# Patch embedding, gated long convolutions and a top-two mixture of experts

A Trainium2 kernel in raw Bass, and a series of changes to it. Each change is traced through the code, then its result is given.

The kernel embeds image patches, runs a two-stage gated long-convolution mixer over 37 positions, and then applies one shared expert and the two chosen of eight experts to each token. Tokens lie in ten tiles of 128 rows, five for each half of the batch, and the routed rows fill 26 further tiles that are scattered to and gathered from DRAM. SP loads inputs, and loads expert weights through a three-slot `stage` ring; the scalar engine copies out of PSUM and makes the high halves of the weights; the vector engine does normalisation, taps, convolution lags and routing; the tensor engine does matmuls and transposes. Each engine runs its own instruction stream, and named semaphores order them. Within the vector engine, `link` adds 1 to `dve_c` and waits for the running total, so a dependent instruction starts after its predecessor has finished.

## The kernel

This version passes the check below. Parts that the changes do not touch are left out, as marked.

~~~python
from contextlib import ExitStack
import concourse.bass as bass
from concourse import mybir
ALU = mybir.AluOpType
ACT = mybir.ActivationFunctionType
F32 = mybir.dt.float32
F16 = mybir.dt.float16
I32 = mybir.dt.int32
AX = mybir.AxisListType
P = 128
B = 32
HB = 2
BH = B // HB
L = 37
LT = P // BH
TH = -(-L // LT)
LP = TH * LT
TILES = HB * TH
COLS = LP * BH
REAL = L * BH
PD = 768
FC = PD // P
D = 192
DT = D - P
ORDER = 2
PE_LAGS = (5, 11)
CB = REAL // 2
E = 8
I = 768
IC = I // P
EPS = 1e-5
LIMIT = 10.0
SILU_LIMIT = 9.999546021312975
SPLIT = COLS // 2
TOPK = 2
NX = E + 1
HI = I // 2
ROUTED = (TOPK * B * L + E * (P - 1)) // P
NT = TILES + ROUTED
GROUP = 8
GROUPS = (ROUTED - 2) // GROUP
assert TILES % 2 == 0 and ROUTED == GROUP * GROUPS + 2
ROW = 4 * P
XW = ROW // 2 + 1
SLOT = 6 * I + 2 * IC * D
W2_AT = 6 * I
CHUNKS = 3
CHUNK = 2 * I
RING = 3
KEPT = 7
TURNED = 4
C_BLIN, C_TAP, C_CONVB, C_ALPHA, C_WINB, C_BMAT = 0, 3, 12, 15, 16, 17
NCH = C_BMAT + ORDER
T_REAL, T_DOWN = 0, TILES
T_FULL, T_TILE = T_DOWN + TILES * E, T_DOWN + TILES * E + TILES
T_ID = T_TILE + ROUTED
T_PAD = T_ID + TILES
NTAB = T_PAD + ROUTED
def build(nc, xtok, pos, ident, steps, w_in, g1, b1, rows, cls, wlin_m, wlin_t, chan_m, chan_t,
          hp_m, hp_t, wout_m, wout_t, gate_m, gate_t, gate_b, tables, upper, w1, w3, w2, out):
    with ExitStack() as ctx:
        def sb(name, shape, dt=F32):
            return ctx.enter_context(nc.sbuf_tensor(name, shape, dt))
        def sem(name):
            return ctx.enter_context(nc.semaphore(name))
        ps = ctx.enter_context(nc.psum_tensor("ps", [P, 8, 512], F32))
        ps_tok = ps[:, 0:6, :].rearrange("p (a b) (h n) -> p a (b h) n", a=HB, h=2)
        ps_flat = ps[:, :, :].rearrange("p b n -> p (b n)")
        def psum16(bank, n):
            return ps[:, bank, 0:n // 2].bitcast(F16)
# ... lines 71 to 96 left out
        hp = [sb("hp_m_sb", [P, ORDER, L]), sb("hp_t_sb", [P, ORDER, L])]
        habs = [sb("habs_m", [P, ORDER, L]), sb("habs_t", [P, ORDER, L])]
        win = [sb("win_m", [P, L]), sb("win_t", [P, L])]
        hrec = sb("hrec", [P, ORDER, L])
        h0 = [sb("h0_m", [P, ORDER]), sb("h0_t", [P, ORDER])]
        step_sb = sb("step_sb", [P, L])
        gate = [sb("gate_m_sb", [P, E]), sb("gate_t_sb", [P, E])]
        gateb_sb = sb("gateb_sb", [P, E])
        stat = sb("stat", [P, TILES, 2, 6])
        mv = sb("mv", [P, TILES, 2])
        std = sb("std", [P, TILES])
        rstd = sb("rstd", [P, TILES])
        h_tok = sb("h_tok", [P, TILES, D])
# ... lines 110 to 129 left out
        LATE = 3
# ... lines 131 to 144 left out
        BLANK_IN = NX - LATE - 2
# ... lines 146 to 153 left out
        POS_AT = FC * (2 * D + P)
# ... lines 155 to 172 left out
        hhl = take(2, 2, HI, dtype=F16)
        hT = take(2, 2, 2 * HI, dtype=F16)
        ybuf = take(2, D)
        x_rows = nc.dram_tensor("x_rows", [ROUTED * P, XW], F32).ap()
        y_rows = nc.dram_tensor("y_rows", [(TOPK * TILES + ROUTED) * P, D], F32).ap()
        names = """s_small s_front s_out ones_set dve_c act_c pool_c wg_ready win_exp hw_ready habs_ready hsum_ready
            xf_turned xf_copied shift_ps shift_set wc_ready cols_ready emb_ready emb_read var_ready std_ready utok_ready uT_ready u_ready zps_ready z_copied
            tap2_ready taps_done xT_ready exp_done rec_ready soft_ready sT_ready s_copied v_ready
            wout_ready o_ready gate_ps gexp gln gsq g1s g2s g3s pos_ready nmx_ready
            blank_set at_copied rows_cleared stats_done xhi_ready xlo_ready m_ready pre_ready pre_copied slots_ready place_ready s_scatter
            hi_split lo_split x_turned x_copied up_done silu_done clip_done h_ready hi_done lo_done h_turned ha_copied
            hb_copied down_done y_copied summed id16_set diag_ready v_base conv_ready s_turned h0_ready""".split()
        S = {n: sem(n) for n in names}
        (s_small, s_front, s_out, ones_set, dve_c, act_c, pool_c, wg_ready, win_exp, hw_ready, habs_ready, hsum_ready,
         xf_turned, xf_copied, shift_ps, shift_set, wc_ready, cols_ready, emb_ready, emb_read, var_ready, std_ready, utok_ready, uT_ready, u_ready, zps_ready, z_copied,
         tap2_ready, taps_done, xT_ready, exp_done, rec_ready, soft_ready, sT_ready, s_copied, v_ready,
         wout_ready, o_ready, gate_ps, gexp, gln, gsq, g1s, g2s, g3s, pos_ready, nmx_ready,
         blank_set, at_copied, rows_cleared, stats_done, xhi_ready, xlo_ready, m_ready, pre_ready, pre_copied, slots_ready, place_ready, s_scatter,
         hi_split, lo_split, x_turned, x_copied, up_done, silu_done, clip_done, h_ready, hi_done, lo_done, h_turned, ha_copied,
         hb_copied, down_done, y_copied, summed, id16_set, diag_ready, v_base, conv_ready, s_turned, h0_ready) = S.values()
        s_x = [sem(f"s_x{j}") for j in range(KEPT)]
# ... lines 194 to 204 left out
        NSMALL = 16 * len(small)
        NFRONT = 16 * len(later)
        N_DMAS = (3, 3, 1)
        EARLY = (NX - LATE) * CHUNKS
        def half(hb):
            return slice(64 * hb, 64 * hb + 64)
        def weights(e, q):
            at = e * SLOT + (q * 3 * I if q < 2 else W2_AT)
            n = 3 if q < 2 else 2
            w = I if q < 2 else IC * D
            return w16[:, at:at + n * w].rearrange("p (a n) -> p a n", a=n)
        def loaded(eng, c):
            eng.wait_ge(s_w[c % RING], 16 * sum(N_DMAS[k % 3] for k in range(c + 1) if k % RING == c % RING))
        def at_least(eng, s, value):
            if not isinstance(value, int) or value > 0:
                eng.wait_ge(s, value)
        def load_chunk(eng, c):
# ... lines 222 to 226 left out
            if q < 2:
                eng.dma_start(stage[:, r, 0:I], src[e, 0:P, :]).then_inc(s_w[r], 16)
                for hb in range(HB):
                    eng.dma_start(stage[half(hb), r, I:2 * I], src[e, P:D, :]).then_inc(s_w[r], 16)
            else:
                eng.dma_start(stage[:, r, 0:IC * D].rearrange("p (c n) -> p c n", c=IC),
                             src[e].rearrange("(c p) n -> p c n", p=P)).then_inc(s_w[r], 16)
        @block.sync
        def _(sp):
            for dst, src in small:
                sp.dma_start(dst, src).then_inc(s_small, 16)
            for t in range(TILES):
                if t >= KEPT:
                    sp.wait_ge(stats_done, t - KEPT + 1)
                    sp.wait_ge(xf_turned, 2 * (t - KEPT + 1))
                sp.dma_start(xt[:, t % KEPT, :], xtok[t]).then_inc(s_x[t % KEPT], 16)
            for dst, src in later:
                sp.dma_start(dst, src).then_inc(s_front, 16)
            for c in range(RING):
                load_chunk(sp, c)
            for c in range(RING, NX * CHUNKS):
                load_chunk(sp, c)
                if c == RING:
                    sp.wait_ge(blank_set, 2)
                    sp.dma_start(x_rows.rearrange("(s p) n -> p s n", p=P), blank).then_inc(rows_cleared, 16)
            sp.wait_ge(s_scatter, 16 * TILES * TOPK)
            def load_x(s, par):
                sp.dma_start(xs_words[:, par, :], x_rows[bass.ts(s - TILES, P), :]).then_inc(s_xs[par], 16)
            def tiles(s0, n):
                for i in range(n):
                    sp.wait_ge(at_copied, s0 + i - TILES + 1)
                    load_x(s0 + i + 2, i % 2)
            load_x(TILES, 0)
            load_x(TILES + 1, 1)
            tiles(TILES, GROUP)
            with sp.Fori(1, GROUPS) as q:
                tiles(q * GROUP + TILES, GROUP)
            for par in range(2):
                sp.wait_ge(s_y[par], 8 * ROUTED)
            for t in range(TILES):
                n = min(LT, L - (t % TH) * LT) * BH
                sp.dma_start(gathered[0:n, t, :, :],
                             y_rows[0:TOPK * TILES * P, :].rearrange("(k t p) n -> p t k n", k=TOPK, t=TILES)[0:n, t, :, :]).then_inc(s_gather[t], 16)
            for hb in range(HB):
                for j in range(TH):
                    n = min(LT, L - j * LT)
                    sp.wait_ge(summed, hb * TH + j + 1)
                    sp.dma_start(out[hb * BH:(hb + 1) * BH, j * LT:j * LT + n, :].rearrange("b l e -> l b e"),
                                 h_tok[0:n * BH, hb * TH + j, :]).then_inc(s_out, 16)
            sp.wait_ge(s_out, 16 * TILES)
# ... lines 277 to 279 left out
            def link(ins):
                chain[0] += 1
                ins.then_inc(pool_c, 1)
                pool.wait_ge(pool_c, chain[0])
# ... lines 284 to 312 left out
            def scatter(k, t):
                n = min(LT, L - (t % TH) * LT) * BH
                pool.indirect_dma_start(x_rows, bass.IndirectOffsetOnAxis(slot_i[0:n, k, t:t + 1], 0),
                                        xr_words[0:n, t, :], None).then_inc(s_scatter, 16)
# ... lines 317 to 337 left out
            def store_y(i):
                pool.wait_ge(y_copied, TILES + i + 1)
                pool.wait_ge(at_copied, i + 1)
                pool.indirect_dma_start(y_rows, bass.IndirectOffsetOnAxis(y_at[:, i % 4, :], 0), ybuf[:, i % 2, :], None).then_inc(s_y[i % 2], 16)
# ... lines 342 to 348 left out
        def _(act):
            chain = [0]
            def link(ins):
                chain[0] += 1
                ins.then_inc(act_c, 1)
                act.wait_ge(act_c, chain[0])
# ... lines 355 to 358 left out
            def split_high(n):
                for c in range(done[0], done[0] + n):
                    e, q = divmod(c, CHUNKS)
                    r = c % RING
                    loaded(act, c)
                    if c == BLANK_IN * CHUNKS:
                        act.wait_ge(rows_cleared, 16)
                    w = weights(e, q)
                    if q < 2:
                        act.activation(w[:, 0:3:2, :], stage[:, r, :].rearrange("p (a n) -> p a n", a=2), ACT.Copy).then_inc(hi_split, 1)
                    else:
                        act.activation(w[:, 0, :], stage[:, r, 0:IC * D], ACT.Copy).then_inc(hi_split, 1)
                done[0] += n
# ... lines 372 to 374 left out
            def sqrt(n, halves=range(HB)):
                for hb in halves:
                    act.wait_ge(var_ready, 2 * n + hb + 1)
                    act.activation(std[:, hb * TH:(hb + 1) * TH], std[:, hb * TH:(hb + 1) * TH], ACT.Sqrt).then_inc(std_ready, 1)
# ... lines 379 to 394 left out
            sqrt(1)
            act.wait_ge(emb_ready, TILES)
            act.wait_ge(shift_ps, 1)
            diagonals(1)
            sqrt(2)
            split_high(1)
            def copy_uT(n, m, t):
                for hb in range(HB):
                    act.wait_ge(uT_ready, 2 * n + hb + 1)
                    act.activation(m[:, hb, :], ps_flat[:, hb * 2048:hb * 2048 + COLS], ACT.Copy).then_inc(u_ready, 1)
                    act.activation(t[half(hb), 0, :], ps_flat[half(hb), hb * 2048 + 1024:hb * 2048 + 1024 + COLS], ACT.Copy).then_inc(u_ready, 1)
            copy_uT(0, u[0], u[1])
            k = 0
            for n, (part, dst) in enumerate(((0, x[0]), (1, x[1]), (2, v))):
# ... lines 409 to 413 left out
                for m in range(2):
                    for hb in range(HB if m == 0 else 1):
                        for s in range(2):
                            act.wait_ge(zps_ready, k + 1)
                            act.activation(z[m][:, hb, s * SPLIT:(s + 1) * SPLIT], ps[:, 5 + k % 3, 0:SPLIT], ACT.Identity,
                                           bias=chan[m][:, C_BLIN + part:C_BLIN + part + 1]).then_inc(z_copied, 1)
                            k += 1
                act.wait_ge(z_copied, k)
                for m in range(2):
                    act.activation(dst[m][:, :, :], z[m][:, :, :], ACT.Identity, bias=chan[m][:, C_CONVB + part:C_CONVB + part + 1],
                                   scale=chan[m][:, C_TAP + 3 * part + 2:C_TAP + 3 * part + 3]).then_inc(tap2_ready, 1)
            def exps(i):
                act.wait_ge(nmx_ready, i + 1)
                for t in range(TILES):
                    act.activation(x_tok[i][:, t, :], ps_tok[:, t // TH, t % TH, 0:D], ACT.Exp, bias=mx[:, i, t:t + 1],
                                   accum_out=sums[:, i, t:t + 1]).then_inc(exp_done, 1)
            def scale_rows(i):
                act.wait_ge(rec_ready, i + 1)
                for t in range(TILES):
                    act.activation(x_tok[i][:, t, :], x_tok[i][:, t, :], ACT.Copy, scale=sums[:, i, t:t + 1]).then_inc(soft_ready, 1)
            def copy_back(i):
                for r in range(4):
                    act.wait_ge(s_turned, 4 * i + r + 1)
                    to = soft[i][0][:, r, :] if r < 2 else soft[i][1][half(r - 2), 0, :]
                    src = ps_flat[:, 3072:3072 + COLS] if r < 2 else ps_flat[half(r - 2), 3072:3072 + COLS]
                    act.activation(to, src, ACT.Copy).then_inc(s_copied, 1)
            exps(0)
            split_high(2)
            scale_rows(0)
            exps(1)
            copy_back(0)
            split_high(1)
            scale_rows(1)
            copy_back(1)
            split_high((NX - LATE) * CHUNKS - done[0] - 1)
            split_high(1)
            sqrt(3)
            for hb in range(HB):
                ts = slice(hb * TH, (hb + 1) * TH)
                act.wait_ge(utok_ready, TILES + (hb + 1) * TH)
                act.activation(xr[:, ts, 0:P], u_tok[:, ts, 0:P], ACT.Copy).then_inc(xhi_ready, 1)
                for r in range(2):
                    ins = act.activation(xr[:, ts, P + r * DT:P + (r + 1) * DT], u_tok[:, ts, P:D], ACT.Copy)
                    if r:
                        ins.then_inc(xhi_ready, 1)
            copy_uT(1, u[0], u[1])
            def silu(s, hh):
                k = 2 * s + hh
                act.wait_ge(up_done, k + 1)
                at_least(act, h_ready, k - 1)
                act.activation(sg[:, hh, :], ps[:, hh, 0:HI], ACT.Silu).then_inc(silu_done, 1)
            def high(s, hh):
                k = 2 * s + hh
                act.wait_ge(h_ready, k + 1)
                at_least(act, h_turned, k - 1)
                act.activation(hhl[:, hh, 0, :], hid[:, hh, :], ACT.Copy).then_inc(hi_done, 1)
            def copy_x(s, par):
                act.wait_ge(x_turned, s + 1)
                at_least(act, up_done, 2 * s - 2)
                act.activation(xT[:, par, :, :].rearrange("p a n -> p (a n)"), psum16(6, ROW), ACT.Copy).then_inc(x_copied, 1)
            def copy_hb(s, par):
                act.wait_ge(h_turned, 2 * s + 2)
                at_least(act, down_done, s - 1)
                act.activation(hT[:, par, 1, :], psum16(5, 2 * HI), ACT.Copy).then_inc(hb_copied, 1)
            def tiles(s0, n, last=False):
                for i in range(n):
                    s, par = s0 + i, i % 2
                    silu(s, 0)
                    copy_hb(s - 1, 1 - par)
                    high(s, 0)
                    silu(s, 1)
                    if not (last and i == n - 1):
                        copy_x(s + 1, 1 - par)
                    high(s, 1)
# ... lines 488 to 494 left out
            for s in range(TILES):
                silu(s, 0)
                if s > 0:
                    copy_hb(s - 1, 1 - s % 2)
                high(s, 0)
                silu(s, 1)
                copy_x(s + 1, 1 - s % 2)
                high(s, 1)
                if s < 4:
                    split_high(2)
                elif done[0] < NX * CHUNKS:
                    split_high(1)
            with act.Fori(0, GROUPS) as q:
                tiles(q * GROUP + TILES, GROUP)
            tiles(NT - 2, 2, last=True)
            copy_hb(NT - 1, 1)
        @block.vector
        def _(dve):
            chain = [0]
            def link(ins):
                chain[0] += 1
                ins.then_inc(dve_c, 1)
                dve.wait_ge(dve_c, chain[0])
            def patch_stats(t):
                dve.wait_ge(s_x[t % KEPT], 16 * (t // KEPT + 1))
                for k in range(2):
                    link(dve.bn_stats(stat[:, t, k, :], xt[:, t % KEPT, k * PD // 2:(k + 1) * PD // 2]))
                dve.bn_aggr(mv[:, t, :], stat[:, t, :, :]).then_inc(stats_done, 1)
                dve.wait_ge(stats_done, t + 1)
            def variances(hb):
                ts = slice(hb * TH, (hb + 1) * TH)
                dve.tensor_scalar(std[:, ts], mv[:, ts, 1], EPS, None, ALU.add).then_inc(var_ready, 1)
            def norm_stats(src, hb):
                for t in range(hb * TH, (hb + 1) * TH):
                    link(dve.bn_stats(stat[:, t, 0, :], src[:, t, :]))
                    link(dve.bn_aggr(mv[:, t, :], stat[:, t, 0:1, :]))
                variances(hb)
            def norm_scale(hb, n):
                t0 = hb * TH
                dve.wait_ge(std_ready, 2 * n + hb + 1)
                link(dve.reciprocal(rstd[:, t0:t0 + TH], std[:, t0:t0 + TH]))
            dve.wait_ge(s_small, NSMALL)
            dve.wait_ge(ones_set, 1)
            for c in range(FC):
                dve.tensor_scalar(wg_sb[:, c, :], w_sb[:, c, :], g1_sb[:, c:c + 1], None, ALU.mult).then_inc(wg_ready, 1)
                dve.tensor_scalar(b1_wide[:, c, :], ones[:, :], b1_sb[:, c:c + 1], None, ALU.mult).then_inc(wg_ready, 1)
            dve.wait_ge(win_exp, 2)
            for k in range(2):
                link(dve.tensor_scalar(win[k][:, :], win[k][:, :], chan[k][:, C_WINB:C_WINB + 1], None, ALU.add))
                dve.tensor_tensor(hp[k][:, :, :], hp[k][:, :, :], win[k][:, :].rearrange("p (a n) -> p a n", a=1).to_broadcast([P, ORDER, L]),
                                  ALU.mult).then_inc(hw_ready, 1)
            patch_stats(0)
            dve.wait_ge(cols_ready, 1)
            dve.scalar_tensor_tensor(out=wg_sb, in0=ps[:, 5, 0:D].rearrange("p (a n) -> p a n", a=1).to_broadcast([P, FC, D]),
                                     scalar=-1.0 / PD, in1=wg_sb, op0=ALU.mult, op1=ALU.add).then_inc(wc_ready, 1)
            for t in range(1, TH):
                patch_stats(t)
            variances(0)
            dve.wait_ge(hsum_ready, 1)
            link(dve.reciprocal(hrec[:, :, :], ps[:, 4, 256:256 + ORDER * L].rearrange("p (o l) -> p o l", o=ORDER)))
            dve.tensor_tensor(shift[:, :], ps[:, 4, 0:D], rows_sb[:, 0, :], ALU.add).then_inc(shift_set, 1)
            dve.wait_ge(shift_set, 1)
            for k in range(2):
                link(dve.tensor_tensor(hp[k][:, :, :], hp[k][:, :, :], hrec[:, :, :], ALU.mult))
                dve.tensor_tensor(h0[k][:, :], hp[k][:, :, 0], chan[k][:, C_BMAT:C_BMAT + ORDER], ALU.add).then_inc(h0_ready, 1)
            for t in range(TH, TILES):
                patch_stats(t)
            variances(1)
            for hb in range(HB):
# ... lines 564 to 566 left out
                for t in range(t0, t0 + TH):
                    dve.wait_ge(emb_ready, t0 + min((t - t0) // 2 * 2 + 2, TH))
                    dve.scalar_tensor_tensor(out=u_tok[:, t, :], in0=ps_tok[:, t // TH, t % TH, 0:D], scalar=rstd[:, t:t + 1],
                                             in1=shift[:, :], op0=ALU.mult, op1=ALU.add).then_inc(emb_read, 1)
                dve.wait_ge(emb_read, t0 + TH)
                norm_stats(u_tok, hb)
            for hb in range(HB):
                t0 = hb * TH
                ts = slice(t0, t0 + TH)
                norm_scale(hb, 1)
                for t in range(t0, t0 + TH):
                    link(dve.tensor_scalar(h_tok[:, t, :], u_tok[:, t, :], mv[:, t, 0:1], rstd[:, t:t + 1], ALU.subtract, ALU.mult))
                link(dve.tensor_tensor(h_tok[:, ts, :], h_tok[:, ts, :], rows_sb[:, 1:2, :].to_broadcast([P, TH, D]), ALU.mult))
                dve.wait_ge(pos_ready, 1)
                link(dve.tensor_tensor(h_tok[:, ts, :], h_tok[:, ts, :], pos_sb[:, :, :], ALU.add))
                link(dve.tensor_copy(h_tok[0:BH, t0, :], cls_sb[:, :]))
                norm_stats(h_tok, hb)
            for hb in range(HB):
                t0 = hb * TH
                ts = slice(t0, t0 + TH)
                norm_scale(hb, 2)
                for t in range(t0, t0 + TH):
                    dve.tensor_scalar(u_tok[:, t, :], h_tok[:, t, :], mv[:, t, 0:1], rstd[:, t:t + 1], ALU.subtract, ALU.mult).then_inc(utok_ready, 1)
                dve.wait_ge(utok_ready, t0 + TH)
                link(dve.tensor_tensor(h_tok[:, ts, :], h_tok[:, ts, :], rows_sb[:, 3:4, :].to_broadcast([P, TH, D]), ALU.add))
            def row_max(i):
                dve.wait_ge(xT_ready, i + 1)
                link(dve.tensor_reduce(mx[:, i, :].rearrange("p (h t) -> p h t", h=HB), ps_tok[:, :, 0:TH, 0:D], AX.X, ALU.max))
                dve.tensor_scalar(mx[:, i, :], mx[:, i, :], -1.0, None, ALU.mult).then_inc(nmx_ready, 1)
            def row_scale(i):
                dve.wait_ge(exp_done, TILES * (i + 1))
                dve.reciprocal(sums[:, i, :], sums[:, i, :]).then_inc(rec_ready, 1)
            for n, (part, dst) in enumerate(((0, x[0]), (1, x[1]), (2, v))):
                dve.wait_ge(tap2_ready, 2 * n + 2)
                z = zs[n % 2]
                for m in range(2):
                    for back in (1, 2):
                        o = back * BH
                        tap = chan[m][:, C_TAP + 3 * part + 2 - back:C_TAP + 3 * part + 3 - back]
                        ins = dve.scalar_tensor_tensor(out=dst[m][:, :, o:], in0=z[m][:, :, 0:COLS - o], scalar=tap,
                                                       in1=dst[m][:, :, o:], op0=ALU.mult, op1=ALU.add)
                        if back == 1:
                            link(ins)
                        else:
                            ins.then_inc(taps_done, 1)
                dve.wait_ge(taps_done, 2 * n + 2)
                if part == 1:
                    row_max(0)
                if part == 2:
                    for m in range(2):
                        dve.tensor_tensor(v[m][:, :, :], v[m][:, :, :], u[m][:, :, :], ALU.add).then_inc(v_base, 1)
            dve.wait_ge(v_base, 2)
            between = {PE_LAGS[0] + 4: lambda: row_scale(0), PE_LAGS[0] + 8: lambda: row_max(1),
                       PE_LAGS[0] + 13: lambda: row_scale(1)}
            for i in range(ORDER):
                first = PE_LAGS[i]
                for m in range(2):
                    link(dve.memset(y[m][:, :, 0:first * BH], 0.0))
                for j in range(first, L):
                    o = j * BH
                    if i == 0 and j in between:
                        between[j]()
                    for m in range(2):
                        if j == first:
                            link(dve.tensor_scalar(y[m][:, :, o:REAL], v[m][:, :, 0:REAL - o], hp[m][:, i, j:j + 1], None, ALU.mult))
                        else:
                            link(dve.scalar_tensor_tensor(out=y[m][:, :, o:REAL], in0=v[m][:, :, 0:REAL - o], scalar=hp[m][:, i, j:j + 1],
                                                          in1=y[m][:, :, o:REAL], op0=ALU.mult, op1=ALU.add))
                dve.wait_ge(conv_ready, i + 1)
                dve.wait_ge(s_copied, 4 * (i + 1))
                for m in range(2):
                    n = HB if m == 0 else 1
                    both = y[m][:, :, 0:REAL].rearrange("p h (b c) -> p h b c", b=2)
                    link(dve.tensor_tensor(both, both, ps[:, 4 * m:4 * m + 2 * n, 0:CB].rearrange("p (h b) c -> p h b c", h=n), ALU.add))
                    link(dve.tensor_tensor(y[m][:, :, 0:REAL], y[m][:, :, 0:REAL], soft[i][m][:, :, 0:REAL], ALU.mult))
                    dve.tensor_tensor(v[m][:, :, 0:REAL], v[m][:, :, 0:REAL], y[m][:, :, 0:REAL], ALU.add).then_inc(v_ready, 1)
                dve.wait_ge(v_ready, 2 * (i + 1))
            for hb in range(HB):
                t0 = hb * TH
                ts = slice(t0, t0 + TH)
                dve.wait_ge(o_ready, (hb + 1) * TH)
                link(dve.tensor_tensor(h_tok[:, ts, :], h_tok[:, ts, :], ps_tok[:, hb, 0:TH, 0:D], ALU.add))
                norm_stats(h_tok, hb)
            for hb in range(HB):
                t0 = hb * TH
                norm_scale(hb, 3)
                for t in range(t0, t0 + TH):
                    dve.tensor_scalar(u_tok[:, t, :], h_tok[:, t, :], mv[:, t, 0:1], rstd[:, t:t + 1], ALU.subtract, ALU.mult).then_inc(utok_ready, 1)
            for hb in range(HB):
                ts = slice(hb * TH, (hb + 1) * TH)
                dve.wait_ge(xhi_ready, 2 * (hb + 1))
                dve.tensor_tensor(xr[:, ts, 2 * P:3 * P], u_tok[:, ts, 0:P], xr[:, ts, 0:P], ALU.subtract).then_inc(xlo_ready, 1)
                for r in range(2):
                    ins = dve.tensor_tensor(xr[:, ts, 3 * P + r * DT:3 * P + (r + 1) * DT], u_tok[:, ts, P:D],
                                            xr[:, ts, P:P + DT], ALU.subtract)
                    if r:
                        ins.then_inc(xlo_ready, 1)
            dve.wait_ge(gate_ps, 1)
            G = gs
            link(dve.tensor_copy(G[:, 6, :].rearrange("p (h n) -> p h n", h=HB), ps[:, 4:6, 0:TH * E]))
            link(dve.tensor_scalar(G[:, 7, :], G[:, 6, :], -1.0, None, ALU.mult))
            dve.tensor_tensor(G[:, 0, :], G[:, 6, :], G[:, 7, :], ALU.max).then_inc(g1s, 1)
            dve.wait_ge(gexp, 1)
            dve.tensor_scalar(G[:, 2, :], G[:, 1, :], 1.0, None, ALU.add).then_inc(g2s, 1)
            dve.wait_ge(g2s, 1)
            link(dve.tensor_scalar(G[:, 8, :], G[:, 2, :], 1.0, None, ALU.subtract))
# ... lines 673 to 680 left out
            def v3(k):
                return G[:, k, :].rearrange("p (t e) -> p t e", e=E)
            def over(k):
                return gr[:, k, :].rearrange("p (t a) -> p t a", a=1).to_broadcast([P, TILES, E])
# ... lines 685 to 695 left out
            def chosen():
                real = tab[:, T_REAL:T_REAL + TILES].rearrange("p (t a) -> p t a", a=1).to_broadcast([P, TILES, E])
                for k in range(TOPK):
                    link(dve.tensor_tensor(v3(10 + k), v3(10 + k), real, ALU.mult))
                dve.tensor_tensor(G[:, 12, :], G[:, 10, :], G[:, 11, :], ALU.add).then_inc(m_ready, 1)
            def copy_counts():
                dve.wait_ge(pre_ready, 1)
                dve.tensor_copy(counts[:, :, :], ps[:, 7, 0:2 * TILES * E].rearrange("p (k n) -> p k n", k=2)).then_inc(pre_copied, 1)
                dve.wait_ge(pre_copied, 1)
            def sum_counts():
                link(dve.memset(run[:, 0, :], 0.0))
                for t in range(TILES):
                    link(dve.tensor_tensor(run[:, t + 1, :], run[:, t, :], counts[:, 1, t * E:(t + 1) * E], ALU.add))
# ... lines 709 to 741 left out
            def clip(s, hh):
                dve.wait_ge(up_done, 2 * s + hh + 1)
                dve.tensor_scalar(uc[:, hh, :], ps[:, 2 + hh, 0:HI], LIMIT, -LIMIT, ALU.min, ALU.max).then_inc(clip_done, 1)
            def hidden(s, hh):
                k = 2 * s + hh
                dve.wait_ge(silu_done, k + 1)
                dve.wait_ge(clip_done, k + 1)
                at_least(dve, lo_done, k - 1)
                dve.scalar_tensor_tensor(out=hid[:, hh, :], in0=sg[:, hh, :], scalar=SILU_LIMIT, in1=uc[:, hh, :],
                                         op0=ALU.min, op1=ALU.mult).then_inc(h_ready, 1)
            def low(s, hh):
                k = 2 * s + hh
                dve.wait_ge(hi_done, k + 1)
                dve.tensor_tensor(hhl[:, hh, 1, :], hid[:, hh, :], hhl[:, hh, 0, :], ALU.subtract).then_inc(lo_done, 1)
            def copy_ha(s, par):
                dve.wait_ge(h_turned, 2 * s + 1)
                at_least(dve, down_done, s - 1)
                dve.tensor_copy(hT[:, par, 0, :], psum16(4, 2 * HI)).then_inc(ha_copied, 1)
            def add_y(s):
                dve.wait_ge(down_done, s + 1)
                dve.tensor_tensor(h_tok[:, s, :], h_tok[:, s, :], ps[:, 7, 0:D], ALU.add).then_inc(y_copied, 1)
            def copy_y(s, par, n_stored):
                dve.wait_ge(down_done, s + 1)
                at_least(dve, s_y[par], n_stored)
                dve.tensor_copy(ybuf[:, par, :], ps[:, 7, 0:D]).then_inc(y_copied, 1)
            def activate(s, hh):
                clip(s, hh)
                hidden(s, hh)
                low(s, hh)
            router = {(0, 0): lambda: largest(0), (0, 1): lambda: (largest(1), chosen()), (1, 0): lambda: (copy_counts(), sum_counts()),
                      (1, 1): lambda: (first_tiles(), token_slots()), (3, 1): tile_places, (4, 1): token_weights}
            for s in range(TILES):
                for hh in range(2):
# ... lines 775 to 779 left out
                    if (s, hh) in router:
                        router[s, hh]()
            def tiles(s0, n, stored=None):
                for i in range(n):
                    s, par = s0 + i, i % 2
                    activate(s, 0)
                    activate(s, 1)
                    if stored is None and i == 0:
                        add_y(s - 1)
                    else:
                        copy_y(s - 1, 1 - par, 16 * ((i - 1) // 2 + (0 if stored is None else stored)))
                    copy_ha(s, par)
            tiles(TILES, GROUP)
            with dve.Fori(1, GROUPS) as q:
                tiles(q * GROUP + TILES, GROUP, stored=q * (GROUP // 2))
            tiles(NT - 2, 2, stored=(ROUTED - 2) // 2)
            copy_y(NT - 1, 1, 16 * (ROUTED // 2 - 1))
            for t in range(TILES):
                n = min(LT, L - (t % TH) * LT) * BH
                dve.wait_ge(s_gather[t], 16)
                for k in range(TOPK):
                    ins = dve.scalar_tensor_tensor(out=h_tok[0:n, t, :], in0=gathered[0:n, t, k, :], scalar=wk[0:n, k, t:t + 1],
                                                   in1=h_tok[0:n, t, :], op0=ALU.mult, op1=ALU.add)
                    if k == TOPK - 1:
                        ins.then_inc(summed, 1)
                    else:
                        link(ins)
        @block.tensor
        def _(pe):
            def mm(o, lhsT, rhs, first, last):
                return pe.matmul(o, lhsT, rhs, start=first, stop=last, skip_group_check=True)
            pe.wait_ge(s_small, NSMALL)
            pe.wait_ge(ones_set, 1)
            pe.wait_ge(wg_ready, 2 * FC)
            for c in range(FC):
                last = mm(ps[:, 5, 0:D], ones[:, :], wg_sb[:, c, :], c == 0, c == FC - 1)
            last.then_inc(cols_ready, 1)
            for c in range(FC):
                last = mm(ps[:, 4, 0:D], b1_wide[:, c, :], w_sb[:, c, :], c == 0, c == FC - 1)
            last.then_inc(shift_ps, 1)
            pe.wait_ge(habs_ready, 2)
            mm(ps[:, 4, 256:256 + ORDER * L], ones[:, :], habs[0][:, :, :].rearrange("p o l -> p (o l)"), True, False)
            mm(ps[:, 4, 256:256 + ORDER * L], ones[0:64, :], habs[1][0:64, :, :].rearrange("p o l -> p (o l)"), False, True).then_inc(hsum_ready, 1)
            def turn_patches(t):
                pe.wait_ge(s_x[t % KEPT], 16 * (t // KEPT + 1))
                for h in range(2):
                    at_least(pe, xf_copied, 2 * t + h - 1)
                    for i in range(FC // 2):
                        c = h * FC // 2 + i
                        last = pe.transpose(ps[:, 6 + h, i * P:(i + 1) * P], xt[:, t % KEPT, c * P:(c + 1) * P], id_sb[:, :])
                    last.then_inc(xf_turned, 1)
            def embed(t):
                pe.wait_ge(xf_copied, 2 * t + 2)
                for c in range(FC):
                    last = mm(ps_tok[:, t // TH, t % TH, 0:D], xf[:, t % TURNED, c, :], wg_sb[:, c, :], c == 0, c == FC - 1)
                last.then_inc(emb_ready, 1)
            turn_patches(0)
            pe.wait_ge(wc_ready, 1)
            for t in range(1, TILES):
                turn_patches(t)
                if t - 1 == TH:
                    pe.wait_ge(shift_set, 1)
                embed(t - 1)
            embed(TILES - 1)
            pe.wait_ge(emb_ready, TILES)
            def transpose_tail(hb, o, t, src=u_tok):
                if hb == 0:
                    return pe.transpose(ps_flat[0:DT, o:o + P], src[:, t, P:D], id_sb[:, :])
                return pe.transpose(ps_flat[:, o:o + P], src[:, t, D - P:D], id_sb[:, :])
            def transpose_u(n):
                for hb in range(HB):
                    for j in range(TH):
                        t = hb * TH + j
                        pe.wait_ge(utok_ready, n * TILES + t + 1)
                        o = hb * 2048 + j * P
                        pe.transpose(ps_flat[:, o:o + P], u_tok[:, t, 0:P], id_sb[:, :])
                        last = transpose_tail(hb, o + 1024, t)
                    last.then_inc(uT_ready, 1)
            pe.wait_ge(s_front, NFRONT)
            pe.wait_ge(emb_read, TILES)
# ... lines 860 to 901 left out
            def long_conv(i):
                pe.wait_ge(diag_ready, 2 * sum(PE_LAGS[0:i + 1]))
                for a in range(3):
                    m, hb = divmod(a, HB)
# ... lines 906 to 914 left out
            pe.wait_ge(taps_done, 2)
            pe.wait_ge(z_copied, k)
            to_tokens(0)
            pe.wait_ge(taps_done, 4)
# ... lines 919 to 929 left out
            for t in range(TILES):
                hb, j = divmod(t, TH)
                cs = slice(j * P, (j + 1) * P)
                mm(ps_tok[:, t // TH, t % TH, 0:D], v[0][:, hb, cs], wout[0][:, :], True, False)
                mm(ps_tok[:, t // TH, t % TH, 0:D], v[1][half(hb), 0, cs], wout[1][half(hb), :], False, True).then_inc(o_ready, 1)
            pe.wait_ge(var_ready, 8)
            transpose_u(1)
            pe.wait_ge(u_ready, 8)
            for t in range(TILES):
                hb, j = divmod(t, TH)
                cs = slice(j * P, (j + 1) * P)
                mm(ps[:, 4 + hb, j * E:(j + 1) * E], u[0][:, hb, cs], gate[0][:, :], True, False)
                last = mm(ps[:, 4 + hb, j * E:(j + 1) * E], u[1][half(hb), 0, cs], gate[1][half(hb), :], False, True)
            last.then_inc(gate_ps, 1)
            def count():
                pe.wait_ge(m_ready, 1)
                n8 = TILES * E
                mm(ps[:, 7, 0:n8], upper_sb[:, :], gs[:, 12, :], True, True)
                mm(ps[:, 7, n8:2 * n8], ones[:, :], gs[:, 12, :], True, True).then_inc(pre_ready, 1)
            def turn_x(s, rows):
                at_least(pe, x_copied, s)
                for a in range(4):
                    last = pe.transpose(psum16(6, ROW)[:, a * P:(a + 1) * P], rows[:, a * P:(a + 1) * P], id16[:, :])
                last.then_inc(x_turned, 1)
            def up(s, par, hh, place):
                pe.wait_ge(x_copied, s + 1)
                at_least(pe, h_ready, 2 * s + hh - 1)
                for n in range(2):
                    for i, (a, b) in enumerate(((0, 0), (0, 1), (2, 0), (1, 2), (3, 2))):
                        at = place + (n * 3 * I + b * I + hh * HI)
                        last = mm(ps[:, 2 * n + hh, 0:HI], xT[:, par, a, :], w16[:, bass.ds(at, HI)], i == 0, i == 4)
                last.then_inc(up_done, 1)
# ... lines 962 to 980 left out
            def place_of(s):
                return pe.value_load(place_i[0:1, bass.ds(s - TILES, 1)], min_val=0, max_val=E * SLOT)
            def turn_loaded(s, par, n):
                pe.wait_ge(s_xs[par], n)
                turn_x(s, xs[:, par, :])
            def turn_shared(s):
                pe.wait_ge(xlo_ready, 2 * (s // TH + 1))
                turn_x(s, xr[:, s, :])
            pe.wait_ge(id16_set, 1)
            turn_shared(0)
            pe.wait_ge(lo_split, CHUNKS)
            for s in range(TILES):
                up(s, s % 2, 0, 0)
                if s > 0:
                    turn_h(s - 1, 1)
                if s == 1:
                    count()
# ... lines 998 to 1007 left out
            pe.wait_ge(place_ready, 1)
            pe.wait_ge(lo_split, NX * CHUNKS)
            def tiles(s0, n, loads, first=False, last=False):
                here = place_of(s0)
                before = 0 if first else place_of(s0 - 1)
                for i in range(n):
                    s, par = s0 + i, i % 2
                    up(s, par, 0, here)
                    turn_h(s - 1, 1)
                    up(s, par, 1, here)
                    if not (last and i == n - 1):
                        turn_loaded(s + 1, 1 - par, 16 * (loads + (i + 1) // 2))
                    down(s - 1, 1 - par, before)
                    before = here
                    if i + 1 < n:
                        here = place_of(s + 1)
                    turn_h(s, 0)
# ... lines 1025 to 1030 left out
def kernel(**inputs):
# ... lines 1032 to 1036 left out
    def tiles(m):
        n = m.shape[2]
        padded = np.zeros((HB, LP, BH, n), f32)
        padded[:, :m.shape[1]] = m.reshape(HB, BH, m.shape[1], n).transpose(0, 2, 1, 3)
        return padded.reshape(TILES, P, n)
    def wide(row):
        return np.ascontiguousarray(np.broadcast_to(row, (P,) + row.shape))
    def split(m):
        return np.ascontiguousarray(m[:P]), np.concatenate([m[P:], m[P:]])
    patches = a["x"].reshape(B, 3, 6, 16, 6, 16).transpose(0, 2, 4, 3, 5, 1).reshape(B, 36, PD)
# ... lines 1047 to 1063 left out
        "cls": np.broadcast_to(a["L0_tok_cls_token"], (BH, D)),
    }
    ins["wlin_m"], ins["wlin_t"] = split(a["L0_attn_W_lin"].T)
    ins["chan_m"], ins["chan_t"] = split(chan)
    ins["hp_m"], ins["hp_t"] = split(a["L0_attn_h_param"].transpose(1, 0, 2)[:, :, :L])
    ins["wout_m"], ins["wout_t"] = split(a["L0_attn_W_out"].T)
    ins["gate_m"], ins["gate_t"] = split(a["L0_ffn_gate_w"])
    ins["gate_b"] = wide(a["L0_ffn_gate_bias"])
    table = np.zeros((P, NTAB), f32)
    where = np.arange(P)[:, None] // BH + LT * (np.arange(TILES)[None, :] % TH)
    table[:, T_REAL:T_REAL + TILES] = where < L
    table[:, T_DOWN:T_FULL] = np.tile(np.arange(E, 0, -1), TILES)
    table[:, T_FULL:T_TILE] = P * np.arange(TILES)
# ... lines 1077 to 1084 left out
    for name, m in ins.items():
        arrays["in_" + name] = np.ascontiguousarray(m)
        args.append(nc.dram_tensor("in_" + name, m.shape, F32, kind="ExternalInput").ap())
    args.append(nc.dram_tensor("out_0", (B, L, D), F32, kind="ExternalOutput").ap())
# ... lines 1089 to 1092 left out
~~~

## The check

Each version is built for the chip and then run in the instruction-level simulator with its race detector on. The run must end, and the outputs must be finite and agree with the reference within bounds. A version can fail by a data race (a PSUM bank conflict among them), a semaphore race, a deadlock, NaN or inf, wrong values, a read of memory that it has not written, or a refusal by the build. The simulator fills memory that was never written with NaN and refuses most reads of bytes that still belong to an earlier tile.

## Change 1, to the kernel above

This one passes the check and is taken as given; a later change starts from it.

~~~diff
--- before.py
+++ after.py
@@ -176,7 +176,7 @@
         x_rows = nc.dram_tensor("x_rows", [ROUTED * P, XW], F32).ap()
         y_rows = nc.dram_tensor("y_rows", [(TOPK * TILES + ROUTED) * P, D], F32).ap()
         names = """s_small s_front s_out ones_set dve_c act_c pool_c wg_ready win_exp hw_ready habs_ready hsum_ready
-            xf_turned xf_copied shift_ps shift_set wc_ready cols_ready emb_ready emb_read var_ready std_ready utok_ready uT_ready u_ready zps_ready z_copied
+            xf_turned xf_copied shift_ps shift_set wc_ready first_added cols_ready emb_ready emb_read var_ready std_ready utok_ready uT_ready u_ready zps_ready z_copied
             tap2_ready taps_done xT_ready exp_done rec_ready soft_ready sT_ready s_copied v_ready
             wout_ready o_ready gate_ps gexp gln gsq g1s g2s g3s pos_ready nmx_ready
             blank_set at_copied rows_cleared stats_done xhi_ready xlo_ready m_ready pre_ready pre_copied slots_ready place_ready s_scatter
@@ -184,7 +184,7 @@
             hb_copied down_done y_copied summed id16_set diag_ready v_base conv_ready s_turned h0_ready""".split()
         S = {n: sem(n) for n in names}
         (s_small, s_front, s_out, ones_set, dve_c, act_c, pool_c, wg_ready, win_exp, hw_ready, habs_ready, hsum_ready,
-         xf_turned, xf_copied, shift_ps, shift_set, wc_ready, cols_ready, emb_ready, emb_read, var_ready, std_ready, utok_ready, uT_ready, u_ready, zps_ready, z_copied,
+         xf_turned, xf_copied, shift_ps, shift_set, wc_ready, first_added, cols_ready, emb_ready, emb_read, var_ready, std_ready, utok_ready, uT_ready, u_ready, zps_ready, z_copied,
          tap2_ready, taps_done, xT_ready, exp_done, rec_ready, soft_ready, sT_ready, s_copied, v_ready,
          wout_ready, o_ready, gate_ps, gexp, gln, gsq, g1s, g2s, g3s, pos_ready, nmx_ready,
          blank_set, at_copied, rows_cleared, stats_done, xhi_ready, xlo_ready, m_ready, pre_ready, pre_copied, slots_ready, place_ready, s_scatter,
@@ -438,11 +438,10 @@
                     src = ps_flat[:, 3072:3072 + COLS] if r < 2 else ps_flat[half(r - 2), 3072:3072 + COLS]
                     act.activation(to, src, ACT.Copy).then_inc(s_copied, 1)
             exps(0)
-            split_high(2)
             scale_rows(0)
             exps(1)
             copy_back(0)
-            split_high(1)
+            split_high(3)
             scale_rows(1)
             copy_back(1)
             split_high((NX - LATE) * CHUNKS - done[0] - 1)
@@ -500,10 +499,7 @@
                 silu(s, 1)
                 copy_x(s + 1, 1 - s % 2)
                 high(s, 1)
-                if s < 4:
-                    split_high(2)
-                elif done[0] < NX * CHUNKS:
-                    split_high(1)
+                split_high((1, 1, 2, 2, 1, 1, 1, 0, 0, 0)[s])
             with act.Fori(0, GROUPS) as q:
                 tiles(q * GROUP + TILES, GROUP)
             tiles(NT - 2, 2, last=True)
@@ -511,6 +507,12 @@
         @block.vector
         def _(dve):
             chain = [0]
+            def put(ins):
+                chain[0] += 1
+                ins.then_inc(dve_c, 1)
+                return chain[0]
+            def settle():
+                dve.wait_ge(dve_c, chain[0])
             def link(ins):
                 chain[0] += 1
                 ins.then_inc(dve_c, 1)
@@ -518,11 +520,13 @@
             def patch_stats(t):
                 dve.wait_ge(s_x[t % KEPT], 16 * (t // KEPT + 1))
                 for k in range(2):
-                    link(dve.bn_stats(stat[:, t, k, :], xt[:, t % KEPT, k * PD // 2:(k + 1) * PD // 2]))
+                    put(dve.bn_stats(stat[:, t, k, :], xt[:, t % KEPT, k * PD // 2:(k + 1) * PD // 2]))
+                settle()
                 dve.bn_aggr(mv[:, t, :], stat[:, t, :, :]).then_inc(stats_done, 1)
-                dve.wait_ge(stats_done, t + 1)
             def variances(hb):
                 ts = slice(hb * TH, (hb + 1) * TH)
+                dve.wait_ge(stats_done, (hb + 1) * TH)
+                settle()
                 dve.tensor_scalar(std[:, ts], mv[:, ts, 1], EPS, None, ALU.add).then_inc(var_ready, 1)
             def norm_stats(src, hb):
                 for t in range(hb * TH, (hb + 1) * TH):
@@ -599,14 +603,17 @@
             for n, (part, dst) in enumerate(((0, x[0]), (1, x[1]), (2, v))):
                 dve.wait_ge(tap2_ready, 2 * n + 2)
                 z = zs[n % 2]
-                for m in range(2):
-                    for back in (1, 2):
+                done = [0, 0]
+                for back in (1, 2):
+                    for m in range(2):
                         o = back * BH
                         tap = chan[m][:, C_TAP + 3 * part + 2 - back:C_TAP + 3 * part + 3 - back]
+                        if back == 2:
+                            dve.wait_ge(dve_c, done[m])
                         ins = dve.scalar_tensor_tensor(out=dst[m][:, :, o:], in0=z[m][:, :, 0:COLS - o], scalar=tap,
                                                        in1=dst[m][:, :, o:], op0=ALU.mult, op1=ALU.add)
                         if back == 1:
-                            link(ins)
+                            done[m] = put(ins)
                         else:
                             ins.then_inc(taps_done, 1)
                 dve.wait_ge(taps_done, 2 * n + 2)
~~~

## Change 2, to the kernel above

~~~diff
--- before.py
+++ after.py
@@ -511,6 +511,12 @@
         @block.vector
         def _(dve):
             chain = [0]
+            def put(ins):
+                chain[0] += 1
+                ins.then_inc(dve_c, 1)
+                return chain[0]
+            def settle():
+                dve.wait_ge(dve_c, chain[0])
             def link(ins):
                 chain[0] += 1
                 ins.then_inc(dve_c, 1)
@@ -587,8 +593,11 @@
                 norm_scale(hb, 2)
                 for t in range(t0, t0 + TH):
                     dve.tensor_scalar(u_tok[:, t, :], h_tok[:, t, :], mv[:, t, 0:1], rstd[:, t:t + 1], ALU.subtract, ALU.mult).then_inc(utok_ready, 1)
-                dve.wait_ge(utok_ready, t0 + TH)
-                link(dve.tensor_tensor(h_tok[:, ts, :], h_tok[:, ts, :], rows_sb[:, 3:4, :].to_broadcast([P, TH, D]), ALU.add))
+            dve.wait_ge(utok_ready, TILES)
+            for hb in range(HB):
+                ts = slice(hb * TH, (hb + 1) * TH)
+                put(dve.tensor_tensor(h_tok[:, ts, :], h_tok[:, ts, :], rows_sb[:, 3:4, :].to_broadcast([P, TH, D]), ALU.add))
+            settle()
             def row_max(i):
                 dve.wait_ge(xT_ready, i + 1)
                 link(dve.tensor_reduce(mx[:, i, :].rearrange("p (h t) -> p h t", h=HB), ps_tok[:, :, 0:TH, 0:D], AX.X, ALU.max))
@@ -599,10 +608,13 @@
             for n, (part, dst) in enumerate(((0, x[0]), (1, x[1]), (2, v))):
                 dve.wait_ge(tap2_ready, 2 * n + 2)
                 z = zs[n % 2]
-                for m in range(2):
-                    for back in (1, 2):
+                done = [0, 0]
+                for back in (1, 2):
+                    for m in range(2):
                         o = back * BH
                         tap = chan[m][:, C_TAP + 3 * part + 2 - back:C_TAP + 3 * part + 3 - back]
+                        if back == 2:
+                            dve.wait_ge(dve_c, done[m])
                         ins = dve.scalar_tensor_tensor(out=dst[m][:, :, o:], in0=z[m][:, :, 0:COLS - o], scalar=tap,
                                                        in1=dst[m][:, :, o:], op0=ALU.mult, op1=ALU.add)
                         if back == 1:
@@ -620,18 +632,19 @@
                        PE_LAGS[0] + 13: lambda: row_scale(1)}
             for i in range(ORDER):
                 first = PE_LAGS[i]
-                for m in range(2):
-                    link(dve.memset(y[m][:, :, 0:first * BH], 0.0))
+                done = [put(dve.memset(y[m][:, :, 0:first * BH], 0.0)) for m in range(2)]
                 for j in range(first, L):
                     o = j * BH
                     if i == 0 and j in between:
                         between[j]()
                     for m in range(2):
+                        dve.wait_ge(dve_c, done[m])
                         if j == first:
-                            link(dve.tensor_scalar(y[m][:, :, o:REAL], v[m][:, :, 0:REAL - o], hp[m][:, i, j:j + 1], None, ALU.mult))
+                            ins = dve.tensor_scalar(y[m][:, :, o:REAL], v[m][:, :, 0:REAL - o], hp[m][:, i, j:j + 1], None, ALU.mult)
                         else:
-                            link(dve.scalar_tensor_tensor(out=y[m][:, :, o:REAL], in0=v[m][:, :, 0:REAL - o], scalar=hp[m][:, i, j:j + 1],
-                                                          in1=y[m][:, :, o:REAL], op0=ALU.mult, op1=ALU.add))
+                            ins = dve.scalar_tensor_tensor(out=y[m][:, :, o:REAL], in0=v[m][:, :, 0:REAL - o], scalar=hp[m][:, i, j:j + 1],
+                                                           in1=y[m][:, :, o:REAL], op0=ALU.mult, op1=ALU.add)
+                        done[m] = put(ins)
                 dve.wait_ge(conv_ready, i + 1)
                 dve.wait_ge(s_copied, 4 * (i + 1))
                 for m in range(2):
~~~

The change interleaves the vector engine's long-convolution updates of `y[0]` and `y[1]` with waits on `done[m]`, reorders the taps, and groups the `h_tok` additions after both halves. Two things are to be checked: whether the last lag's writes to `y[m]` are complete before the addition of `ps` reads them, and whether each `back == 2` tap starts after its `back == 1` write to `dst[m]`.

The loop ends at lag 36 with an update of `y[0]` and then one of `y[1]`. If lag 35 took counts n+1 and n+2 of `dve_c`, lag 36 takes n+3 and n+4, and its two `dve.wait_ge(dve_c, done[m])` ask for n+1 and n+2. The next waits are on `conv_ready` and `s_copied`, which no `put` increments. Then `dve.tensor_tensor(both, both,` reads columns 0 to 591 of `y[0]`, of which n+3 wrote 576 to 591. Nothing has waited beyond n+2, so that read races with the write. `y[1]` is covered by the `link` around the `y[0]` addition.

The Trainium skill's page "VectorE: DVE Perf Modes" reports that one intervening DVE op removed such stale reads. The `y[1]` update intervenes here, so the check's rule is broken, while by that measurement a chip may not be harmed.

At the taps `done` stays `[0, 0]` and its wait asks for 0, but `link(ins)` still stands under `if back == 1:`. Both `back == 1` writes are therefore complete before any `back == 2` tap.

Verdict: it fails with a data race.

Result: the version failed with a data race.

~~~text
RaceCondition: Single-core race (core 0)
READ(slots) without proper synchronization with prior op WRITE(slots) which is DVE instruction #228, but this READ is only synchronized with DVE instructions through #227.
Prior Instruction I-2007 : DVE TensorScalarPtr wait:S[dve_c]>=160 out=[dt.float32@slots_set+25152:[[31104, 128], [640, 2], [1, 16]]] in=[dt.float32@slots_set+22656:[[31104, 128], [640, 2], [1, 16]], dt.float32@hp_m_sb_set+36:[[74, 128], [1, 1]], dt.float32@slots_set+25152:[[31104, 128], [640, 2], [1, 16]]] op0=AluOpType.mult reverse0=False op1=AluOpType.add reverse1=False apply_transpose=False is_tensor_scalar_addr=False is_scalar_tensor_tensor=True is_tensor_tensor_scan=False negate_second_output=False  update:S[dve_c]++1
[cut]
~~~

## Change 3, on top of change 1

~~~diff
--- before.py
+++ after.py
@@ -23,7 +23,7 @@
 D = 192
 DT = D - P
 ORDER = 2
-PE_LAGS = (5, 11)
+PE_LAGS = (5, 10)
 CB = REAL // 2
 E = 8
 I = 768
@@ -438,10 +438,11 @@
                     src = ps_flat[:, 3072:3072 + COLS] if r < 2 else ps_flat[half(r - 2), 3072:3072 + COLS]
                     act.activation(to, src, ACT.Copy).then_inc(s_copied, 1)
             exps(0)
+            split_high(2)
             scale_rows(0)
             exps(1)
             copy_back(0)
-            split_high(3)
+            split_high(1)
             scale_rows(1)
             copy_back(1)
             split_high((NX - LATE) * CHUNKS - done[0] - 1)
@@ -499,7 +500,10 @@
                 silu(s, 1)
                 copy_x(s + 1, 1 - s % 2)
                 high(s, 1)
-                split_high((1, 1, 2, 2, 1, 1, 1, 0, 0, 0)[s])
+                if s < 4:
+                    split_high(2)
+                elif done[0] < NX * CHUNKS:
+                    split_high(1)
             with act.Fori(0, GROUPS) as q:
                 tiles(q * GROUP + TILES, GROUP)
             tiles(NT - 2, 2, last=True)
@@ -530,8 +534,10 @@
                 dve.tensor_scalar(std[:, ts], mv[:, ts, 1], EPS, None, ALU.add).then_inc(var_ready, 1)
             def norm_stats(src, hb):
                 for t in range(hb * TH, (hb + 1) * TH):
-                    link(dve.bn_stats(stat[:, t, 0, :], src[:, t, :]))
-                    link(dve.bn_aggr(mv[:, t, :], stat[:, t, 0:1, :]))
+                    put(dve.bn_stats(stat[:, t, 0, :], src[:, t, :]))
+                settle()
+                for t in range(hb * TH, (hb + 1) * TH):
+                    put(dve.bn_aggr(mv[:, t, :], stat[:, t, 0:1, :]))
                 variances(hb)
             def norm_scale(hb, n):
                 t0 = hb * TH
@@ -591,8 +597,11 @@
                 norm_scale(hb, 2)
                 for t in range(t0, t0 + TH):
                     dve.tensor_scalar(u_tok[:, t, :], h_tok[:, t, :], mv[:, t, 0:1], rstd[:, t:t + 1], ALU.subtract, ALU.mult).then_inc(utok_ready, 1)
-                dve.wait_ge(utok_ready, t0 + TH)
-                link(dve.tensor_tensor(h_tok[:, ts, :], h_tok[:, ts, :], rows_sb[:, 3:4, :].to_broadcast([P, TH, D]), ALU.add))
+            dve.wait_ge(utok_ready, TILES)
+            for hb in range(HB):
+                ts = slice(hb * TH, (hb + 1) * TH)
+                put(dve.tensor_tensor(h_tok[:, ts, :], h_tok[:, ts, :], rows_sb[:, 3:4, :].to_broadcast([P, TH, D]), ALU.add))
+            settle()
             def row_max(i):
                 dve.wait_ge(xT_ready, i + 1)
                 link(dve.tensor_reduce(mx[:, i, :].rearrange("p (h t) -> p h t", h=HB), ps_tok[:, :, 0:TH, 0:D], AX.X, ALU.max))
@@ -627,25 +636,31 @@
                        PE_LAGS[0] + 13: lambda: row_scale(1)}
             for i in range(ORDER):
                 first = PE_LAGS[i]
-                for m in range(2):
-                    link(dve.memset(y[m][:, :, 0:first * BH], 0.0))
+                done = [put(dve.memset(y[m][:, :, 0:first * BH], 0.0)) for m in range(2)]
                 for j in range(first, L):
                     o = j * BH
                     if i == 0 and j in between:
                         between[j]()
                     for m in range(2):
+                        dve.wait_ge(dve_c, done[m])
                         if j == first:
-                            link(dve.tensor_scalar(y[m][:, :, o:REAL], v[m][:, :, 0:REAL - o], hp[m][:, i, j:j + 1], None, ALU.mult))
+                            ins = dve.tensor_scalar(y[m][:, :, o:REAL], v[m][:, :, 0:REAL - o], hp[m][:, i, j:j + 1], None, ALU.mult)
                         else:
-                            link(dve.scalar_tensor_tensor(out=y[m][:, :, o:REAL], in0=v[m][:, :, 0:REAL - o], scalar=hp[m][:, i, j:j + 1],
-                                                          in1=y[m][:, :, o:REAL], op0=ALU.mult, op1=ALU.add))
+                            ins = dve.scalar_tensor_tensor(out=y[m][:, :, o:REAL], in0=v[m][:, :, 0:REAL - o], scalar=hp[m][:, i, j:j + 1],
+                                                           in1=y[m][:, :, o:REAL], op0=ALU.mult, op1=ALU.add)
+                        done[m] = put(ins)
                 dve.wait_ge(conv_ready, i + 1)
                 dve.wait_ge(s_copied, 4 * (i + 1))
                 for m in range(2):
                     n = HB if m == 0 else 1
                     both = y[m][:, :, 0:REAL].rearrange("p h (b c) -> p h b c", b=2)
-                    link(dve.tensor_tensor(both, both, ps[:, 4 * m:4 * m + 2 * n, 0:CB].rearrange("p (h b) c -> p h b c", h=n), ALU.add))
-                    link(dve.tensor_tensor(y[m][:, :, 0:REAL], y[m][:, :, 0:REAL], soft[i][m][:, :, 0:REAL], ALU.mult))
+                    dve.wait_ge(dve_c, done[m])
+                    done[m] = put(dve.tensor_tensor(both, both, ps[:, 4 * m:4 * m + 2 * n, 0:CB].rearrange("p (h b) c -> p h b c", h=n), ALU.add))
+                for m in range(2):
+                    dve.wait_ge(dve_c, done[m])
+                    done[m] = put(dve.tensor_tensor(y[m][:, :, 0:REAL], y[m][:, :, 0:REAL], soft[i][m][:, :, 0:REAL], ALU.mult))
+                for m in range(2):
+                    dve.wait_ge(dve_c, done[m])
                     dve.tensor_tensor(v[m][:, :, 0:REAL], v[m][:, :, 0:REAL], y[m][:, :, 0:REAL], ALU.add).then_inc(v_ready, 1)
                 dve.wait_ge(v_ready, 2 * (i + 1))
             for hb in range(HB):
@@ -801,16 +816,18 @@
                 tiles(q * GROUP + TILES, GROUP, stored=q * (GROUP // 2))
             tiles(NT - 2, 2, stored=(ROUTED - 2) // 2)
             copy_y(NT - 1, 1, 16 * (ROUTED // 2 - 1))
-            for t in range(TILES):
-                n = min(LT, L - (t % TH) * LT) * BH
-                dve.wait_ge(s_gather[t], 16)
+            for t in range(TILES + 1):
                 for k in range(TOPK):
-                    ins = dve.scalar_tensor_tensor(out=h_tok[0:n, t, :], in0=gathered[0:n, t, k, :], scalar=wk[0:n, k, t:t + 1],
-                                                   in1=h_tok[0:n, t, :], op0=ALU.mult, op1=ALU.add)
-                    if k == TOPK - 1:
-                        ins.then_inc(summed, 1)
+                    a = t - k
+                    if not 0 <= a < TILES:
+                        continue
+                    if k == 0:
+                        dve.wait_ge(s_gather[a], 16)
                     else:
-                        link(ins)
+                        dve.wait_ge(first_added, a + 1)
+                    n = min(LT, L - (a % TH) * LT) * BH
+                    dve.scalar_tensor_tensor(out=h_tok[0:n, a, :], in0=gathered[0:n, a, k, :], scalar=wk[0:n, k, a:a + 1], in1=h_tok[0:n, a, :],
+                                             op0=ALU.mult, op1=ALU.add).then_inc((first_added, summed)[k], 1)
         @block.tensor
         def _(pe):
             def mm(o, lhsT, rhs, first, last):
~~~

The change lowers the second `PE_LAGS` entry, restores the earlier `split_high` spacing, and interleaves independent vector work in `norm_stats`, the long convolution and the final gathered sum. Two things are to be checked: whether `first_added` and `summed` order both additions to each `h_tok` tile and its store, and whether each step on `y[m]` waits through `done[m]` for the previous write.

Turn t of the final loop issues `k == 0` on tile t, then `k == 1` on tile t - 1. Eleven turns give ten of each. The first addition on tile a is increment a + 1 of `first_added`, and the second waits for `dve.wait_ge(first_added, a + 1)` on the same FIFO queue. One DMA loads both `k` rows of `gathered` for a tile, so the wait on `s_gather[a]` for 16 covers both additions. `summed` is raised only by `k == 1`, so `sp.wait_ge(summed, hb * TH + j + 1)` holds each store until both additions are done.

The memsets set `done[0]` and `done[1]`. Each lag up to 36 waits for the count of the previous write to its own `y[m]` and replaces it by its own `put`; the `link` in `row_max(1)` only raises `dve_c` further. After lag 36 the addition of `ps` waits for that lag, the product with `soft` waits for the addition, and the update of `v[m]` waits for the product. `v_ready` at `2 * (i + 1)` closes the stage before the next memsets. In `norm_stats`, `settle()` stands between the `bn_stats` and the `bn_aggr` calls, and the `settle()` in `variances` covers the `bn_aggr` writes.

Verdict: it passes the check.

Result: the version passed the check.

## Change 4, on top of change 3

~~~diff
--- before.py
+++ after.py
@@ -524,20 +524,16 @@
             def patch_stats(t):
                 dve.wait_ge(s_x[t % KEPT], 16 * (t // KEPT + 1))
                 for k in range(2):
-                    put(dve.bn_stats(stat[:, t, k, :], xt[:, t % KEPT, k * PD // 2:(k + 1) * PD // 2]))
-                settle()
+                    link(dve.bn_stats(stat[:, t, k, :], xt[:, t % KEPT, k * PD // 2:(k + 1) * PD // 2]))
                 dve.bn_aggr(mv[:, t, :], stat[:, t, :, :]).then_inc(stats_done, 1)
+                dve.wait_ge(stats_done, t + 1)
             def variances(hb):
                 ts = slice(hb * TH, (hb + 1) * TH)
-                dve.wait_ge(stats_done, (hb + 1) * TH)
-                settle()
                 dve.tensor_scalar(std[:, ts], mv[:, ts, 1], EPS, None, ALU.add).then_inc(var_ready, 1)
             def norm_stats(src, hb):
                 for t in range(hb * TH, (hb + 1) * TH):
-                    put(dve.bn_stats(stat[:, t, 0, :], src[:, t, :]))
-                settle()
-                for t in range(hb * TH, (hb + 1) * TH):
-                    put(dve.bn_aggr(mv[:, t, :], stat[:, t, 0:1, :]))
+                    link(dve.bn_stats(stat[:, t, 0, :], src[:, t, :]))
+                    link(dve.bn_aggr(mv[:, t, :], stat[:, t, 0:1, :]))
                 variances(hb)
             def norm_scale(hb, n):
                 t0 = hb * TH
@@ -585,7 +581,8 @@
                 ts = slice(t0, t0 + TH)
                 norm_scale(hb, 1)
                 for t in range(t0, t0 + TH):
-                    link(dve.tensor_scalar(h_tok[:, t, :], u_tok[:, t, :], mv[:, t, 0:1], rstd[:, t:t + 1], ALU.subtract, ALU.mult))
+                    put(dve.tensor_scalar(h_tok[:, t, :], u_tok[:, t, :], mv[:, t, 0:1], rstd[:, t:t + 1], ALU.subtract, ALU.mult))
+                settle()
                 link(dve.tensor_tensor(h_tok[:, ts, :], h_tok[:, ts, :], rows_sb[:, 1:2, :].to_broadcast([P, TH, D]), ALU.mult))
                 dve.wait_ge(pos_ready, 1)
                 link(dve.tensor_tensor(h_tok[:, ts, :], h_tok[:, ts, :], pos_sb[:, :, :], ALU.add))
~~~

The change restores per-instruction waits in `patch_stats` and `norm_stats`, removes both waits from `variances`, and issues the `h_tok` normalisations of one half with `put` before a single `settle`. Two things are to be checked: whether every `mv` entry is complete when `variances` reads it at each call, and whether all `h_tok` writes of the half have landed before the multiplication by `rows_sb`.

`patch_stats` links both `bn_stats`, and after `bn_aggr` it waits for `stats_done` at `t + 1`. `variances(0)` follows tile 4, so the wait for 5 has passed; `variances(1)` follows tile 9 and the wait for 10. The other six of the eight calls come from `norm_stats`, where `link` around each `bn_aggr` waits for that instruction's own count of `dve_c`. At every call the five `mv[:, ts, 1]` entries are complete before the read. `stats_done` still rises once per tile, which is what SP counts before it refills an `xt` slot.

In the normalisation, `norm_scale` links the reciprocal that writes `rstd`. Five `put` calls then write `h_tok[:, t, :]` for five different `t`, from `u_tok`, `mv` and `rstd`; none reads what another writes. They raise `chain[0]` by 5, and `settle()` waits for that total, so all five have landed before the multiplication by `rows_sb[:, 1:2, :]`. The same wait ends their reads of `mv` before `norm_stats(h_tok, hb)` rewrites it.

Verdict: it passes the check.

Result: the version passed the check.

## Change 5, on top of change 3

~~~diff
--- before.py
+++ after.py
@@ -23,7 +23,7 @@
 D = 192
 DT = D - P
 ORDER = 2
-PE_LAGS = (5, 10)
+PE_LAGS = (6, 9)
 CB = REAL // 2
 E = 8
 I = 768
@@ -100,7 +100,7 @@
         hrec = sb("hrec", [P, ORDER, L])
         h0 = [sb("h0_m", [P, ORDER]), sb("h0_t", [P, ORDER])]
         step_sb = sb("step_sb", [P, L])
-        gate = [sb("gate_m_sb", [P, E]), sb("gate_t_sb", [P, E])]
+        gate = [sb("gate_m_sb", [P, E]), sb("gate_t_sb", [P, HB * E])]
         gateb_sb = sb("gateb_sb", [P, E])
         stat = sb("stat", [P, TILES, 2, 6])
         mv = sb("mv", [P, TILES, 2])
@@ -438,11 +438,10 @@
                     src = ps_flat[:, 3072:3072 + COLS] if r < 2 else ps_flat[half(r - 2), 3072:3072 + COLS]
                     act.activation(to, src, ACT.Copy).then_inc(s_copied, 1)
             exps(0)
-            split_high(2)
             scale_rows(0)
             exps(1)
             copy_back(0)
-            split_high(1)
+            split_high(3)
             scale_rows(1)
             copy_back(1)
             split_high((NX - LATE) * CHUNKS - done[0] - 1)
@@ -585,7 +584,8 @@
                 ts = slice(t0, t0 + TH)
                 norm_scale(hb, 1)
                 for t in range(t0, t0 + TH):
-                    link(dve.tensor_scalar(h_tok[:, t, :], u_tok[:, t, :], mv[:, t, 0:1], rstd[:, t:t + 1], ALU.subtract, ALU.mult))
+                    put(dve.tensor_scalar(h_tok[:, t, :], u_tok[:, t, :], mv[:, t, 0:1], rstd[:, t:t + 1], ALU.subtract, ALU.mult))
+                settle()
                 link(dve.tensor_tensor(h_tok[:, ts, :], h_tok[:, ts, :], rows_sb[:, 1:2, :].to_broadcast([P, TH, D]), ALU.mult))
                 dve.wait_ge(pos_ready, 1)
                 link(dve.tensor_tensor(h_tok[:, ts, :], h_tok[:, ts, :], pos_sb[:, :, :], ALU.add))
@@ -632,8 +632,7 @@
                     for m in range(2):
                         dve.tensor_tensor(v[m][:, :, :], v[m][:, :, :], u[m][:, :, :], ALU.add).then_inc(v_base, 1)
             dve.wait_ge(v_base, 2)
-            between = {PE_LAGS[0] + 4: lambda: row_scale(0), PE_LAGS[0] + 8: lambda: row_max(1),
-                       PE_LAGS[0] + 13: lambda: row_scale(1)}
+            between = {PE_LAGS[0]: lambda: (row_scale(0), row_max(1)), PE_LAGS[0] + 6: lambda: row_scale(1)}
             for i in range(ORDER):
                 first = PE_LAGS[i]
                 done = [put(dve.memset(y[m][:, :, 0:first * BH], 0.0)) for m in range(2)]
@@ -685,7 +684,8 @@
                         ins.then_inc(xlo_ready, 1)
             dve.wait_ge(gate_ps, 1)
             G = gs
-            link(dve.tensor_copy(G[:, 6, :].rearrange("p (h n) -> p h n", h=HB), ps[:, 4:6, 0:TH * E]))
+            link(dve.tensor_copy(G[:, 6, :].rearrange("p (h j e) -> p j h e", h=HB, j=TH),
+                                 ps[:, 4, 0:TILES * E].rearrange("p (j h e) -> p j h e", j=TH, h=HB)))
             link(dve.tensor_scalar(G[:, 7, :], G[:, 6, :], -1.0, None, ALU.mult))
             dve.tensor_tensor(G[:, 0, :], G[:, 6, :], G[:, 7, :], ALU.max).then_inc(g1s, 1)
             dve.wait_ge(gexp, 1)
@@ -959,12 +959,6 @@
             pe.wait_ge(var_ready, 8)
             transpose_u(1)
             pe.wait_ge(u_ready, 8)
-            for t in range(TILES):
-                hb, j = divmod(t, TH)
-                cs = slice(j * P, (j + 1) * P)
-                mm(ps[:, 4 + hb, j * E:(j + 1) * E], u[0][:, hb, cs], gate[0][:, :], True, False)
-                last = mm(ps[:, 4 + hb, j * E:(j + 1) * E], u[1][half(hb), 0, cs], gate[1][half(hb), :], False, True)
-            last.then_inc(gate_ps, 1)
             def count():
                 pe.wait_ge(m_ready, 1)
                 n8 = TILES * E
@@ -1012,6 +1006,12 @@
                 turn_x(s, xr[:, s, :])
             pe.wait_ge(id16_set, 1)
             turn_shared(0)
+            for j in range(TH):
+                cs = slice(j * P, (j + 1) * P)
+                for hb in range(HB):
+                    mm(ps[:, 4, (HB * j + hb) * E:(HB * j + hb + 1) * E], u[0][:, hb, cs], gate[0][:, :], True, False)
+                last = mm(ps[:, 4, HB * j * E:HB * (j + 1) * E], u[1][:, 0, cs], gate[1][:, :], False, True)
+            last.then_inc(gate_ps, 1)
             pe.wait_ge(lo_split, CHUNKS)
             for s in range(TILES):
                 up(s, s % 2, 0, 0)
@@ -1091,7 +1091,10 @@
     ins["chan_m"], ins["chan_t"] = split(chan)
     ins["hp_m"], ins["hp_t"] = split(a["L0_attn_h_param"].transpose(1, 0, 2)[:, :, :L])
     ins["wout_m"], ins["wout_t"] = split(a["L0_attn_W_out"].T)
-    ins["gate_m"], ins["gate_t"] = split(a["L0_ffn_gate_w"])
+    ins["gate_m"] = a["L0_ffn_gate_w"][:P]
+    ins["gate_t"] = np.zeros((P, HB * E), f32)
+    for hb in range(HB):
+        ins["gate_t"][64 * hb:64 * hb + 64, hb * E:(hb + 1) * E] = a["L0_ffn_gate_w"][P:]
     ins["gate_b"] = wide(a["L0_ffn_gate_bias"])
     table = np.zeros((P, NTAB), f32)
     where = np.arange(P)[:, None] // BH + LT * (np.arange(TILES)[None, :] % TH)
~~~

The change moves the gate matmuls after `turn_shared(0)`, packs them into PSUM bank 4 with a block-shaped `gate_t`, alters `PE_LAGS`, and moves the `between` and `split_high` calls. Two things are to be checked: whether both `hb` partial sums still have their written bits set when the `u[1]` matmul accumulates, and whether `row_max(1)` at lag `PE_LAGS[0]` waits only on work that can finish by then.

For each `j`, the two `u[0]` matmuls pass `True` as `first`: hb 0 writes columns 16j to 16j+7 of bank 4, hb 1 writes 16j+8 to 16j+15. The `u[1]` matmul covers all 16 with `False`. The Trainium skill's page "PSUM — Partial Sum Buffer" states that a first matmul clears the written bits of its whole 2 KiB bank on the quadrants it writes, and that a later matmul overwrites where a bit is clear.

The hb 1 matmul therefore clears the bits that hb 0 had just set. `u[1]` adds to the upper 8 columns but overwrites the lower 8, so the five hb 0 tiles keep the 64-channel tail and lose the 128-channel part. `G[:, 6, :]` takes these as gate logits, and the router picks experts and weights from them.

At lag 6, `row_scale(0)` waits for the ten `exps(0)`, whose `nmx_ready` came from `row_max(0)` in the tap loop. `row_max(1)` waits on `xT_ready` for `x[1]`, whose taps were waited for before the lags. The damage is batches 0 to 15 routed on wrong logits.

Verdict: it gives wrong values.

Result: the version gave wrong values.

~~~text
output 0 (32, 37, 192): relative error 3.526e-01 (under 2e-2 is asked for); farthest at (5, 21, 57): -19.274776458740234 for 38.18309020996094
~~~
